# A change to a kernel

A Trainium2 kernel in raw Bass for eight cores. Each change is traced through the code before it is run; then its result is given, and at the end why.

## The inputs

From the reference program:

~~~python
kernel_name = 'mk_seq_postln_d1_jaxref_2048_bd54ba'
def setup_inputs(seed: int = 0):
    np.random.seed(seed)
    _w = jnp.asarray
    def _L0_attn_setup():
        import jax, jax.numpy as jnp
        import numpy as np
        B, T, D = (4, 2048, 2048)
        HS, NH, NG = (128, 16, 4)
        R = NH // NG
        key = jax.random.key(seed)
        ks = jax.random.split(key, 8)
        s = 0.02
        return {'x': jax.random.normal(ks[0], (B, T, D), dtype=jnp.float32), 'WQ': jax.random.normal(ks[1], (HS * NH, D), dtype=jnp.float32) * s, 'bQ': jax.random.normal(ks[2], (HS * NH,), dtype=jnp.float32) * s, 'WK': jax.random.normal(ks[3], (HS * NG, D), dtype=jnp.float32) * s, 'bK': jax.random.normal(ks[4], (HS * NG,), dtype=jnp.float32) * s, 'WV': jax.random.normal(ks[5], (HS * NG, D), dtype=jnp.float32) * s, 'bV': jax.random.normal(ks[6], (HS * NG,), dtype=jnp.float32) * s, 'proj': jax.random.normal(ks[7], (HS * NH, D), dtype=jnp.float32) * s}
    _L0_attn_in = _L0_attn_setup()
    def _L0_ffn_setup():
        import jax, jax.numpy as jnp
        import numpy as np
        HIDDEN = 2048
        INTER = 5632
        B, S = (2, 2048)
        def _ternary(key, shape):
            return jax.random.randint(key, shape, -1, 2).astype(jnp.float32)
        key = jax.random.key(seed)
        ks = jax.random.split(key, 7)
        x = jax.random.normal(ks[0], (B, S, HIDDEN), dtype=jnp.float32)
        gate_w = _ternary(ks[1], (INTER, HIDDEN))
        up_w = _ternary(ks[2], (INTER, HIDDEN))
        down_w = _ternary(ks[3], (HIDDEN, INTER))
        gate_s = jax.random.uniform(ks[4], (INTER,), minval=0.01, maxval=0.1, dtype=jnp.float32)
        up_s = jax.random.uniform(ks[5], (INTER,), minval=0.01, maxval=0.1, dtype=jnp.float32)
        down_s = jax.random.uniform(ks[6], (HIDDEN,), minval=0.01, maxval=0.1, dtype=jnp.float32)
        return {'x': x, 'gate_w': gate_w, 'up_w': up_w, 'down_w': down_w, 'gate_s': gate_s, 'up_s': up_s, 'down_s': down_s}
    _L0_ffn_in = _L0_ffn_setup()
    _d = {
        "L0_attn_x": _L0_attn_in["x"],
        "L0_attn_WQ": _L0_attn_in["WQ"],
        "L0_attn_bQ": _L0_attn_in["bQ"],
        "L0_attn_WK": _L0_attn_in["WK"],
        "L0_attn_bK": _L0_attn_in["bK"],
        "L0_attn_WV": _L0_attn_in["WV"],
        "L0_attn_bV": _L0_attn_in["bV"],
        "L0_attn_proj": _L0_attn_in["proj"],
        "L0_ffn_gate_w": _L0_ffn_in["gate_w"],
        "L0_ffn_up_w": _L0_ffn_in["up_w"],
        "L0_ffn_down_w": _L0_ffn_in["down_w"],
        "L0_ffn_gate_s": _L0_ffn_in["gate_s"],
        "L0_ffn_up_s": _L0_ffn_in["up_s"],
        "L0_ffn_down_s": _L0_ffn_in["down_s"],
    }
    _x0 = _d["L0_attn_x"]
    _d["L0_attn_x"] = jax.random.normal(jax.random.fold_in(jax.random.key(seed), 1), (2, 4096, 2048), dtype=_x0.dtype)
    del _x0
    return _d
~~~

## The kernel

This version passes the check below.

~~~python
import math
import numpy as np
import ml_dtypes
import concourse.bass as bass
import concourse.mybir as mybir
from concourse.bass_utils import run_bass_kernel_spmd
F32 = mybir.dt.float32
BF16 = mybir.dt.bfloat16
AF = mybir.ActivationFunctionType
OP = mybir.AluOpType
AX = mybir.AxisListType
D = 2048
CT = 16
DQ = 512
T = 4096
NQ = 1024
NT = 8
IT = 44
EPS = 1e-5
RSQ = math.sqrt(128.0)
NEG = -1.0e30
BASE = 16512
KB = 1024
class Prog:
    def __init__(self, nc):
        self.nc = nc
        self.sems = {}
        self.cnt = {}
        self.q = {"sync": [], "gpsimd": [], "scalar": [], "tensor": [], "vector": []}
        self.own = {"tensor": "pe", "vector": "ve", "scalar": "se", "gpsimd": "ge"}
    def sem(self, name):
        if name not in self.sems:
            self.sems[name] = self.nc.alloc_semaphore(name)
            self.cnt[name] = 0
        return name
    def op(self, eng, fn, waits=(), inc=True):
        name = self.sem(self.own[eng]) if inc else None
        self.q[eng].append((fn, [w for w in waits if w is not None], name, 1))
        if not inc:
            return None
        self.cnt[name] += 1
        return (name, self.cnt[name])
    def pe(self, fn, waits=(), inc=False):
        return self.op("tensor", fn, waits, inc)
    def ve(self, fn, waits=(), inc=True):
        return self.op("vector", fn, waits, inc)
    def se(self, fn, waits=(), inc=True):
        return self.op("scalar", fn, waits, inc)
    def dma(self, eng, fn, sem, waits=()):
        name = self.sem(sem)
        self.q[eng].append((fn, [w for w in waits if w is not None], name, 16))
        self.cnt[name] += 16
        return (name, self.cnt[name])
    def wait(self, eng, waits):
        self.q[eng].append((None, [w for w in waits if w is not None], None, 0))
    def emit(self):
        with self.nc.Block() as blk:
            for eng, items in self.q.items():
                def body(e, items=items):
                    seen = {}
                    for fn, waits, name, k in items:
                        for s, v in waits:
                            if seen.get(s, 0) < v:
                                e.wait_ge(self.sems[s], v)
                                seen[s] = v
                        if fn is not None:
                            ins = fn(e)
                            if name is not None:
                                ins.then_inc(self.sems[name], k)
                start = {"sync": blk.sync, "gpsimd": blk.gpsimd, "scalar": blk.scalar,
                                 "tensor": blk.tensor, "vector": blk.vector}[eng]
                start(body)
def build_program():
    nc = bass.Bass("TRN2", target_bir_lowering=False)
    def din(name, shape, dt=F32):
        return nc.dram_tensor(name, shape, dt, kind="ExternalInput").ap()
    xT = din("xT", [NT, 128, CT, 512])
    xq = din("xq", [NT, 128, D])
    wkd = din("wkd", [128, CT, DQ])
    wvd = din("wvd", [128, CT, DQ])
    wqd = din("wqd", [CT, 128, 4, DQ])
    prd = din("prd", [4, 4, 128, 4, 512])
    gud = din("gud", [IT, 128, 2, CT, 128])
    dnd = din("dnd", [4, 11, 128, 4, 512])
    bkd = din("bkd", [128, 4])
    bqd = din("bqd", [128, 4, 4])
    bqr = din("bqr", [4, DQ])
    bvr = din("bvr", [1, DQ])
    gsd = din("gsd", [128, IT])
    usd = din("usd", [128, IT])
    dsd = din("dsd", [1, D])
    mskd = din("mskd", [128, 512], BF16)
    idbd = din("idbd", [128, 128], BF16)
    outd = nc.dram_tensor("outd", [NQ, D], F32, kind="ExternalOutput").ap()
    x1fd = nc.dram_tensor("x1fd", [NQ, D], F32, kind="Internal").ap()
    out_r = outd.rearrange("(q p) o -> q p o", p=128)
    x1f_r = x1fd.rearrange("(q p) o -> q p o", p=128)
    x1f_c = x1fd.rearrange("(q p) o -> p q o", p=128)
    def sb(name, shape, dt, kb):
        return nc.alloc_sbuf_tensor_at(name, [128] + shape, dt, offset=BASE + int(kb * KB))
    KV = [80, 88, 96, 104, 112, 120, 24, 16]
    kT = [sb("kT%d" % j, [4, 512], BF16, KV[j]) for j in range(NT)]
    vv = [sb("vv%d" % j, [4, 512], BF16, KV[j] + 4) for j in range(NT)]
    wk = sb("wk", [CT, DQ], BF16, 0)
    wv = sb("wv", [CT, DQ], BF16, 64)
    wqs = sb("wqs", [CT, DQ], BF16, 152)
    xown = sb("xown", [CT, 512], BF16, 16)
    xown4 = [sb("xown4", [CT, 128], BF16, 192), sb("xown5", [CT, 128], BF16, 196)]
    xch = [sb("xch0", [CT, 512], BF16, 32), sb("xch1", [CT, 512], BF16, 48)]
    stg = [sb("stg%d" % i, [4, 512], F32, 168 + 8 * i) for i in range(3)]
    pjs = sb("pjs", [4, D], BF16, 128)
    qT = sb("qT", [4, NQ], BF16, 144)
    qn = sb("qn", [DQ], BF16, 205)
    LSC = [sb("lsc0", [4, 512], F32, 32), sb("lsc1", [3, 512], F32, 40)]
    LPP = [sb("lpp0", [4, 512], BF16, 184), sb("lpp1", [3, 512], BF16, 188)]
    LZN = sb("lzn", [512], BF16, 46)
    USC = sb("usc_", [8, 512], F32, 152)
    UPP = sb("upp", [8, 512], BF16, 184)
    UZN = sb("uzn", [512], BF16, 78)
    x1b = sb("x1b", [D], BF16, 74)
    y1 = [sb("y1%d" % i, [D], F32, kb) for i, kb in enumerate((168, 176, 152, 160))]
    pt = [sb("pt%d" % i, [4, 128], BF16, 192 + i) for i in range(4)]
    zT = [sb("zT%d" % i, [4, 128], BF16, 196 + i) for i in range(4)]
    x1T = [sb("x1T0", [CT, 512], BF16, 0), sb("x1T1", [CT, 512], BF16, 16)]
    gu = [sb("gu%d" % i, [2, CT, 128], BF16, 32 + 8 * i) for i in range(4)]
    hT = [sb("hT0", [IT, 512], BF16, 64), sb("hT1", [IT, 512], BF16, 108)]
    dT = [sb("dT%d" % i, [4, 512], BF16, 152 + 4 * i) for i in range(8)]
    sil = [sb("sil%d" % i, [512], F32, 200 + 2 * i) for i in range(2)]
    y2 = sb("y2", [NT, D], F32, 0)
    x1r = sb("x1r", [NT, 512], F32, 184)
    dsb = [sb("dsb0", [512], F32, 200), sb("dsb1", [512], F32, 202)]
    bvb = sb("bvb", [DQ], F32, 200)
    bqb = sb("bqb", [DQ], F32, 202)
    msk = sb("msk", [512], BF16, 204)
    o = 206.0
    def small(name, shape, dt=F32, size=4):
        nonlocal o
        t = sb(name, shape, dt, o)
        o += -(-math.prod(shape) * size // 32) * 32 / KB
        return t
    gsc = small("gsc", [IT])
    usc = small("usc", [IT])
    bkc = small("bkc", [4])
    bqc = small("bqc", [4])
    bq16 = small("bq16", [4, 4])
    idb = small("idb", [128], BF16, 2)
    mx = small("mx", [2, 8])
    nmx = small("nmx", [NT])
    sm = small("sm", [NT, 2])
    rec = small("rec", [NT])
    st = small("st", [2, 4, 6])
    mv = small("mv", [2, 2])
    ve_ = small("vpe", [2])
    lnv = small("lnv", [2])
    rstd = small("rstd", [2])
    st2 = sb("st2", [NT, 4, 6], F32, 204)
    mv2 = sb("mv2", [NT, 2], F32, 205)
    lv2 = sb("lv2", [NT, 3], F32, 205.25)
    assert o <= 207.8
    bank = [nc.alloc_psum_tensor("pb%d" % i, [128, 512], F32) for i in range(8)]
    bankb = [b[:].bitcast(BF16) for b in bank]
    P = Prog(nc)
    bf = [None] * 8
    t_wk, t_wv = [None] * CT, [None] * CT
    t_x = [[None] * CT for _ in range(NT)]
    def load_piece(dst, src, lo, hi, sem, table, waits=()):
        tk = P.dma("gpsimd", lambda e: e.dma_start(out=dst[:, lo:hi, :], in_=src[:, lo:hi, :]),
                   sem, waits)
        for ct in range(lo, hi):
            table[ct] = tk
    def load_x(j, waits):
        for p in range(4):
            load_piece(xch[j % 2], xT[j], 4 * p, 4 * p + 4, "x%d_%d" % (j % 2, p), t_x[j],
                       waits if p == 0 else ())
    cuts0 = [0, 1, 2, 4, 6, 8, 10, 12, 14, 16]
    for p, (lo, hi) in enumerate(zip(cuts0, cuts0[1:])):
        load_piece(wk, wkd, lo, hi, "wk%d" % p, t_wk)
        load_piece(xch[0], xT[0], lo, hi, "xa%d" % p, t_x[0])
        load_piece(wv, wvd, lo, hi, "wv%d" % p, t_wv)
    load_x(1, [t_x[0][12]])
    t_c = {}
    def const(nm, dst, src, waits=()):
        t_c[nm] = P.dma("sync", lambda e: e.dma_start(out=dst, in_=src), "c_" + nm, waits)
    const("bkc", bkc[:], bkd)
    const("bq16", bq16[:], bqd, [t_x[0][4]])
    for nm, dst, src in (("idb", idb[:], idbd), ("msk", msk[:], mskd), ("gsc", gsc[:], gsd),
                         ("usc", usc[:], usd), ("bvb", bvb[:], bvr.broadcast_to([128, DQ]))):
        const(nm, dst, src)
    const("bqr", stg[0][:], bqr.unsqueeze(0).broadcast_to([128, 4, DQ]), [t_x[1][15]])
    t_bqc = P.ve(lambda e: e.tensor_reduce(bqc[:], bq16[:], axis=AX.X, op=OP.add), [t_c["bq16"]])
    t_stg = [None, None, None]
    t_wq, t_pj = [None] * CT, [None] * 16
    fold_q = []
    def stage(src, table, i, dst, b, gate=None):
        tl = P.dma("sync", lambda e: e.dma_start(out=stg[b][:], in_=src), "stg%d" % b,
                   [t_stg[b], gate])
        fold_q.append((b, tl, table, i, dst))
    def fold():
        b, tl, table, i, dst = fold_q.pop(0)
        t1 = P.ve(lambda e: e.tensor_add(stg[b][:, 0:2, :], stg[b][:, 0:2, :], stg[b][:, 2:4, :]),
                  [tl])
        t_stg[b] = table[i] = P.ve(
            lambda e: e.tensor_add(dst, stg[b][:, 0, :], stg[b][:, 1, :]), [t1])
        return b
    n_wq = n_pj = 0
    def stage_wq(b, gate=None):
        nonlocal n_wq
        i = n_wq
        n_wq += 1
        stage(wqd[i], t_wq, i, wqs[:, i, :], b, gate)
    def stage_pj(b):
        nonlocal n_pj
        i = n_pj
        n_pj += 1
        g, c = i // 4, i % 4
        stage(prd[g, c], t_pj, i, pjs[:, g, c * 512:(c + 1) * 512], b)
    def folds_wq(n):
        for _ in range(n):
            b = fold()
            if n_wq < CT:
                stage_wq(b)
            else:
                stage_pj(b)
    def folds_pj(n):
        for _ in range(n):
            b = fold()
            if n_pj < 16 and not (b == 2 and n_pj >= 9):
                stage_pj(b)
    t_kT = [[None] * 4 for _ in range(NT)]
    t_vv = [None] * 32
    t_own = [None] * 6
    t_qT = [None] * NT
    t_kv = [None] * NT
    def evac_k(j, dq, bk, tm):
        t_kT[j][dq] = bf[bk] = P.se(lambda e: e.activation(
            out=kT[j][:, dq, :], in_=bank[bk][:], func=AF.Identity,
            bias=bkc[:, dq:dq + 1]), [tm, t_c["bkc"]])
    def evac_v(j, sv, bk, tm):
        t_vv[j * 4 + sv] = bf[bk] = P.ve(lambda e: e.tensor_add(
            vv[j][:, sv, :], bank[bk][:], bvb[:]), [tm, t_c["bvb"]])
    def mm_k(j, dq, ct, bk, waits, inc):
        return P.pe(lambda e: e.matmul(
            bank[bk][:], wk[:, ct, dq * 128:(dq + 1) * 128], xch[j % 2][:, ct, :],
            start=(ct == 0), stop=(ct == CT - 1)), waits, inc)
    def mm_v(j, sv, ct, bk, waits, inc):
        return P.pe(lambda e: e.matmul(
            bank[bk][:], xch[j % 2][:, ct, sv * 128:(sv + 1) * 128], wv[:, ct, :],
            start=(ct == 0), stop=(ct == CT - 1)), waits, inc)
    def k_group(j, dq, bk):
        for ct in range(CT):
            tm = mm_k(j, dq, ct, bk, [t_x[j][ct], bf[bk] if ct == 0 else None], ct == CT - 1)
        evac_k(j, dq, bk, tm)
    def v_group(j, sv, bk):
        for ct in range(CT):
            tm = mm_v(j, sv, ct, bk, [t_wv[ct], bf[bk] if ct == 0 else None], ct == CT - 1)
        evac_v(j, sv, bk, tm)
        t_kv[j] = tm
    def k_outer(j):
        for ct in range(CT):
            for dq in range(4):
                tm = mm_k(j, dq, ct, dq, [t_x[j][ct], bf[dq] if ct == 0 else None], ct == CT - 1)
                if ct == CT - 1:
                    evac_k(j, dq, dq, tm)
    def own_copy(j):
        dst = xown[:, :, j * 128:(j + 1) * 128] if j < 4 else xown4[j - 4][:]
        t_own[j] = P.ve(lambda e: e.tensor_copy(dst, xch[j % 2][:, :, 0:128]),
                        [t_x[j][ct] for ct in range(CT)])
    def kv_first():
        for ct in range(CT):
            last = ct == CT - 1
            for dq in range(4):
                tm = mm_k(0, dq, ct, dq, [t_wk[ct], t_x[0][ct]], last)
                if last:
                    evac_k(0, dq, dq, tm)
            for sv in range(4):
                tm = mm_v(0, sv, ct, 4 + sv, [t_wv[ct]], last)
                if last:
                    evac_v(0, sv, 4 + sv, tm)
        t_kv[0] = tm
        own_copy(0)
    def q_batch():
        for ct in range(CT):
            for dq in range(4):
                tm = P.pe(lambda e, ct=ct, dq=dq: e.matmul(
                    bank[dq][:], wqs[:, ct, dq * 128:(dq + 1) * 128], xown[:, ct, :],
                    start=(ct == 0), stop=(ct == CT - 1)),
                    [t_wq[ct], t_own[3], bf[dq]] if ct == 0 else [t_wq[ct]], ct == CT - 1)
                if ct == CT - 1:
                    t_qT[0] = bf[dq] = P.se(lambda e, dq=dq: e.activation(
                        out=qT[:, dq, 0:512], in_=bank[dq][:], func=AF.Identity,
                        bias=bqc[:, dq:dq + 1]), [tm, t_bqc])
        for i in range(1, 4):
            t_qT[i] = t_qT[0]
    t_qn = [None] * NT
    t_qn_free = None
    t_bqb = None
    def q_tile(i, bk):
        src = xown4[i - 4][:] if i < 6 else xch[i % 2][:, :, 0:128]
        for ct in range(CT):
            tm = P.pe(lambda e, ct=ct: e.matmul(
                bank[bk][:], src[:, ct, :], wqs[:, ct, :],
                start=(ct == 0), stop=(ct == CT - 1)),
                [bf[bk], t_wq[CT - 1], t_own[5]] if ct == 0 else (), ct == CT - 1)
        if i > 5:
            t_kv[i] = tm
        t_qn[i] = bf[bk] = P.ve(lambda e: e.tensor_add(qn[:], bank[bk][:], bqb[:]),
                                [tm, t_bqb, t_qn_free])
    def q_turn(i, bk):
        nonlocal t_qn_free
        for dq in range(4):
            tm = P.pe(lambda e, dq=dq: e.transpose(
                bankb[bk][:, dq * 128:(dq + 1) * 128], qn[:, dq * 128:(dq + 1) * 128],
                idb[:]), [bf[bk], t_qn[i], t_c["idb"]] if dq == 0 else (), dq == 3)
        t_qn_free = tm
        t_qT[i] = bf[bk] = P.se(lambda e: e.activation(
            out=qT[:, :, i * 128:(i + 1) * 128],
            in_=bankb[bk][:, 0:512].rearrange("p (d t) -> p d t", d=4), func=AF.Copy), [tm])
    kv_first()
    stage_wq(1, t_x[1][15])
    stage_wq(2)
    for j in range(1, 7):
        load_x(j + 1, [t_kv[j - 1], t_own[j - 1]])
        if j == 1:
            k_outer(j)
        else:
            for dq in range(4):
                k_group(j, dq, dq)
                if j == 6 and dq == 0:
                    q_turn(5, 6)
                    q_tile(4, 4)
                if j == 6 and dq == 1:
                    q_turn(4, 7)
        if j == 6:
            folds_pj(2)
        for sv in range(4):
            v_group(j, sv, 4 + sv)
        if j <= 5:
            own_copy(j)
        if j == 1:
            t = P.ve(lambda e: e.tensor_add(stg[0][:, 0:2, :], stg[0][:, 0:2, :], stg[0][:, 2:4, :]),
                     [t_c["bqr"]])
            t_bqb = t_stg[0] = P.ve(
                lambda e: e.tensor_add(bqb[:], stg[0][:, 0, :], stg[0][:, 1, :]), [t])
            stage_wq(0)
        if j < 5:
            folds_wq([0, 3, 4, 4, 5][j])
        if j == 5:
            folds_pj(3)
            q_batch()
            q_tile(5, 5)
            folds_pj(3)
        if j == 6:
            folds_pj(2)
    order = [3, 2, 1, 0, 7, 6, 5, 4]
    place = {i: m for m, i in enumerate(order)}
    S_BANKS, T_BANKS, Z_BANK = [2, 3], [4, 5, 7], 6
    ns = nt = npt = 0
    t_sc = {}
    t_pp = {}
    t_zn_free = None
    t_pt = [None] * 4
    t_zT = [None] * 4
    t_zTr = [None] * NT
    t_exp = [None] * NT
    t_nm = [None] * NT
    t_z = [None] * NT
    t_zn = [None] * NT
    t_x1b = [None] * NT
    t_xb_free = None
    t_st1 = [None] * NT
    t_xq = [None] * NT
    t_x1T = [None] * NT
    t_stat = [None] * NT
    t_rec = [None] * NT
    t_norm = [None] * NT
    t_n = [None] * NT
    def sc_of(i):
        return (USC, "u") if i > 3 else (LSC[(3 - i) % 2], (3 - i) % 2)
    def pp_of(i):
        return (UPP, "u") if i > 3 else (LPP[(3 - i) % 2], (3 - i) % 2)
    buf1 = [0, 1, 0, 1, 0, 1, 2, 3]
    def load_xq(m):
        i, b = order[m], buf1[m]
        w = [t_st1[order[m - 2]], t_x1b[order[m - 2]]] if 2 <= m < 6 else ([t_stg[b]] if m < 2 else [t_exp[4][-1]])
        t_xq[i] = P.dma("sync", lambda e: e.dma_start(out=y1[b][:], in_=xq[i]), "xq%d" % b,
                        [t for t in w if t is not None])
    def scores(i):
        nonlocal ns
        b = place[i] % 2
        buf, key = sc_of(i)
        for c in range(i, -1, -1):
            bk = S_BANKS[ns % 2]
            ns += 1
            for dq in range(4):
                tm = P.pe(lambda e, c=c, dq=dq, bk=bk: e.matmul(
                    bank[bk][:], qT[:, dq, i * 128:(i + 1) * 128], kT[c][:, dq, :],
                    start=(dq == 0), stop=(dq == 3 and c < i)),
                    [bf[bk], t_qT[i], t_kT[c][3]] if dq == 0 else (), dq == 3 and c < i)
            if c == i:
                tm = P.pe(lambda e, bk=bk: e.matmul(
                    bank[bk][:], idb[:], msk[:], start=False, stop=True), [t_c["msk"], t_c["idb"]], True)
            tv = bf[bk] = P.ve(lambda e, c=c, bk=bk: e.tensor_scalar(
                out=buf[:, i - c, :], in0=bank[bk][:], scalar1=1.0, scalar2=None,
                op0=OP.mult, op1=OP.max, accum_out=mx[:, b, c:c + 1]), [tm, t_sc.get(key)])
        tn = P.ve(lambda e: e.tensor_reduce(
            nmx[:, i:i + 1], mx[:, b, 0:i + 1], axis=AX.X, op=OP.max, negate=True), [tv])
        t_nm[i] = tn
    def softmax(i):
        buf, key = sc_of(i)
        pb, pkey = pp_of(i)
        tn = t_nm[i]
        n = i + 1
        cuts = [(0, (n + 1) // 2, 0), ((n + 1) // 2, n, 1)] if n > 2 else [(0, n, 0)]
        te = []
        for lo, hi, h in cuts:
            te.append(P.se(lambda e, lo=lo, hi=hi, h=h: e.activation(
                out=pb[:, lo:hi, :], in_=buf[:, lo:hi, :], func=AF.Exp,
                bias=nmx[:, i:i + 1], scale=1.0, accum_out=sm[:, i, h:h + 1]), [tn, t_pp.get(pkey)]))
        t_sc[key] = te[-1]
        t_exp[i] = [te[0] if p < cuts[0][1] else te[-1] for p in range(n)]
    def turn_p(i, c):
        nonlocal nt, npt
        pb, pkey = pp_of(i)
        bk = T_BANKS[nt % 3]
        nt += 1
        r = npt % 4
        npt += 1
        for j in range(4):
            tm = P.pe(lambda e, j=j: e.transpose(
                bankb[bk][:, j * 128:(j + 1) * 128], pb[:, i - c, j * 128:(j + 1) * 128], idb[:]),
                [bf[bk], t_exp[i][i - c]] if j == 0 else (), j == 3)
        t_pp[pkey] = tm
        tv = bf[bk] = P.se(lambda e: e.activation(
            out=pt[r][:].rearrange("p j t -> p (j t)"), in_=bankb[bk][:, 0:512], func=AF.Copy),
            [tm, t_pt[r]])
        return r, tv
    def values(i, hooks=None):
        hooks = hooks or {}
        cs = list(range(i, -1, -1))
        ready = {}
        for m in range(len(cs) + 2):
            if m < len(cs):
                ready[m] = turn_p(i, cs[m])
            if m >= 2:
                c = cs[m - 2]
                r, tv = ready[m - 2]
                for j in range(4):
                    first, last = m == 2 and j == 0, m == len(cs) + 1 and j == 3
                    tm = P.pe(lambda e, c=c, r=r, j=j, first=first, last=last: e.matmul(
                        bank[Z_BANK][:], pt[r][:, j, :], vv[c][:, j, :],
                        start=first, stop=last),
                        [tv, t_vv[c * 4 + 3], bf[Z_BANK] if first else None] if j == 0 else (), j == 3)
                t_pt[r] = tm
            if m in hooks:
                hooks[m]()
        t_z[i] = tm
        zn = UZN if i > 3 else LZN
        t_zn[i] = bf[Z_BANK] = P.ve(lambda e: e.tensor_copy(zn[:], bank[Z_BANK][:]),
                                    [tm, t_zn_free])
    def turn_z(i):
        nonlocal nt, t_zn_free
        zn = UZN if i > 3 else LZN
        bk = T_BANKS[nt % 3]
        nt += 1
        for d in range(4):
            tm = P.pe(lambda e, d=d: e.transpose(
                bankb[bk][:, d * 128:(d + 1) * 128], zn[:, d * 128:(d + 1) * 128], idb[:]),
                [bf[bk], t_zn[i]] if d == 0 else (), d == 3)
        t_zn_free = tm
        t_zTr[i] = bf[bk] = P.ve(lambda e: e.tensor_copy(
            zT[i % 4][:].rearrange("p d t -> p (d t)"), bankb[bk][:, 0:512]), [tm, t_zT[i % 4]])
    def reciprocal(i):
        if i > 1:
            t1 = P.ve(lambda e: e.tensor_scalar(
                out=rec[:, i:i + 1], in0=sm[:, i, 0:1], scalar1=sm[:, i, 1:2], scalar2=RSQ,
                op0=OP.add, op1=OP.mult), [t_exp[i][-1]])
        else:
            t1 = P.ve(lambda e: e.tensor_scalar(
                out=rec[:, i:i + 1], in0=sm[:, i, 0:1], scalar1=RSQ, scalar2=None,
                op0=OP.mult), [t_exp[i][-1]])
        t_rec[i] = P.ve(lambda e: e.reciprocal(rec[:, i:i + 1], rec[:, i:i + 1]), [t1])
    def project(i, c, pb):
        b, h = buf1[place[i]], place[i] % 2
        if c == 0:
            reciprocal(i)
        for d in range(4):
            tm = P.pe(lambda e, d=d: e.matmul(
                bank[pb][:], zT[i % 4][:, d, :], pjs[:, d, c * 512:(c + 1) * 512],
                start=(d == 0), stop=(d == 3)),
                [bf[pb], t_zTr[i], t_pj[15]] if d == 0 else (), d == 3)
        ty = bf[pb] = P.ve(lambda e: e.scalar_tensor_tensor(
            out=y1[b][:, c * 512:(c + 1) * 512], in0=bank[pb][:], scalar=rec[:, i:i + 1],
            in1=y1[b][:, c * 512:(c + 1) * 512], op0=OP.mult, op1=OP.add),
            [tm, t_rec[i], t_xq[i]])
        ts = P.ve(lambda e: e.bn_stats(out=st[:, h, c, :], in_=y1[b][:, c * 512:(c + 1) * 512]),
                  [ty])
        t_zT[i % 4] = tm
        if c == 3:
            t1 = P.ve(lambda e: e.bn_aggr(out=mv[:, h, :], in_=st[:, h].rearrange("p a s -> p (a s)")),
                      [ts])
            t_stat[i] = P.ve(lambda e: e.tensor_scalar(
                out=ve_[:, h:h + 1], in0=mv[:, h, 1:2], scalar1=float(EPS), scalar2=None, op0=OP.add),
                [t1])
    def norm_a(i):
        b, h = buf1[place[i]], place[i] % 2
        t1 = P.se(lambda e: e.activation(out=lnv[:, h:h + 1], in_=ve_[:, h:h + 1], func=AF.Ln), [t_stat[i]])
        t1 = P.se(lambda e: e.activation(out=rstd[:, h:h + 1], in_=lnv[:, h:h + 1], func=AF.Exp,
                                         scale=-0.5), [t1])
        t_n[i] = P.ve(lambda e: e.tensor_scalar(
            out=y1[b][:], in0=y1[b][:], scalar1=mv[:, h, 0:1], scalar2=rstd[:, h:h + 1],
            op0=OP.subtract, op1=OP.mult), [t1])
        t_st1[i] = P.dma("sync", lambda e: e.dma_start(out=x1f_r[i], in_=y1[b][:]), "x1f%d" % b, [t_n[i]])
    def norm_b(i):
        m, b = place[i], buf1[place[i]]
        t_x1b[i] = P.se(lambda e: e.activation(out=x1b[:], in_=y1[b][:], func=AF.Copy),
                        [t_n[i], t_xb_free])
        if m + 2 < 6:
            load_xq(m + 2)
    def turn_x1(i):
        nonlocal nt, t_xb_free
        for h in range(2):
            bk = T_BANKS[nt % 3]
            nt += 1
            for d in range(8):
                tm = P.pe(lambda e, d=d, h=h, bk=bk: e.transpose(
                    bankb[bk][:, d * 128:(d + 1) * 128],
                    x1b[:, (h * 8 + d) * 128:(h * 8 + d + 1) * 128], idb[:]),
                    [bf[bk], t_x1b[i]] if d == 0 else (), d == 7)
            src = bankb[bk].rearrange("p (d t) -> p d t", d=8)
            dst = x1T[i // 4][:, h * 8:h * 8 + 8, (i % 4) * 128:(i % 4 + 1) * 128]
            if h == 0:
                ta = bf[bk] = P.se(lambda e, dst=dst, src=src: e.activation(
                    out=dst, in_=src, func=AF.Copy), [tm])
            else:
                tb = bf[bk] = P.ve(lambda e, dst=dst, src=src: e.tensor_copy(dst, src), [tm])
        t_xb_free = tm
        t_x1T[i] = [ta, tb]
    t_gu = [[None, None] for _ in range(IT)]
    t_gu_free = [None] * 4
    gu_at = {}
    ngu = 0
    t_sil = [None] * 2
    t_h = [[None, None] for _ in range(IT)]
    nu = 0
    def load_gu(it, waits=()):
        nonlocal ngu
        s = ngu % 4
        ngu += 1
        gu_at[it] = (s, P.dma("gpsimd", lambda e: e.dma_start(out=gu[s][:], in_=gud[it]),
                              "gu%d" % s, list(waits) + [t_gu_free[s]]))
    def half(it, tch, w, bk, more=()):
        s, tg = gu_at[it]
        xw = [t for i in range(4 * tch, 4 * tch + 4) for t in t_x1T[i]]
        for ct in range(CT):
            tm = P.pe(lambda e, ct=ct: e.matmul(
                bank[bk][:], gu[s][:, w, ct, :], x1T[tch][:, ct, :],
                start=(ct == 0), stop=(ct == CT - 1)),
                [tg, bf[bk]] + xw if ct == 0 else (), ct == CT - 1)
        t_gu_free[s] = tm
        return tm
    def unit(it, tch, gb, ub, more=(), between=()):
        nonlocal nu
        s = nu % 2
        nu += 1
        tm = half(it, tch, 0, gb)
        ta = bf[gb] = P.se(lambda e: e.activation(
            out=sil[s][:], in_=bank[gb][:], func=AF.Silu, scale=gsc[:, it:it + 1]),
            [tm, t_sil[s], t_c["gsc"], *more])
        for fn in between:
            fn()
        tm = half(it, tch, 1, ub)
        t_h[it][tch] = bf[ub] = t_sil[s] = P.ve(lambda e: e.scalar_tensor_tensor(
            out=hT[tch][:, it, :], in0=bank[ub][:], scalar=usc[:, it:it + 1],
            in1=sil[s][:], op0=OP.mult, op1=OP.mult), [tm, ta, t_c["usc"], *more])
    q_tile(6, 1)
    k_group(7, 0, 0)
    q_turn(6, 5)
    scores(3)
    softmax(3)
    folds_pj(2)
    k_group(7, 1, 1)
    k_group(7, 2, 0)
    values(3)
    scores(2)
    softmax(2)
    folds_pj(1)
    turn_z(3)
    k_group(7, 3, 1)
    q_tile(7, 0)
    values(2)
    scores(1)
    softmax(1)
    folds_pj(1)
    turn_z(2)
    q_turn(7, 5)
    v_group(7, 0, 1)
    values(1)
    scores(0)
    softmax(0)
    folds_pj(1)
    turn_z(1)
    v_group(7, 1, 0)
    folds_pj(1)
    v_group(7, 2, 1)
    load_xq(0)
    load_xq(1)
    values(0)
    v_group(7, 3, 0)
    turn_z(0)
    FIRST = 6
    for it in range(4):
        load_gu(it, [t_z[0], t_zn_free, t_kv[7]] if it == 0 else ())
    u_more = [t_vv[31], t_qn[7]]
    def part(i, c, pb):
        return lambda: project(i, c, pb)
    prev = None
    for i, lo in ((7, 3), (6, 2), (5, 1), (4, 0)):
        scores(i)
        if prev is not None:
            turn_x1(lo + 1)
        softmax(i)
        if prev is not None:
            turn_z(prev)
        project(lo, 0, 0)
        project(lo, 1, 1)
        values(i, {1: part(lo, 2, 0), 2: part(lo, 3, 1), i - 1: lambda lo=lo: norm_a(lo),
                   i + 1: lambda lo=lo: norm_b(lo)})
        prev = i
    load_xq(6)
    load_xq(7)
    project(7, 0, 0)
    project(7, 1, 1)
    turn_x1(0)
    project(7, 2, 7)
    project(7, 3, 6)
    turn_z(4)
    unit(0, 0, 0, 1, u_more, [lambda: norm_a(7)])
    norm_b(7)
    load_gu(4)
    project(6, 0, 7)
    project(6, 1, 6)
    unit(1, 0, 0, 1, u_more, [part(6, 2, 7), part(6, 3, 6), lambda: turn_x1(7), lambda: norm_a(6)])
    norm_b(6)
    load_gu(5)
    project(5, 0, 7)
    project(5, 1, 6)
    unit(2, 0, 0, 1, u_more, [part(5, 2, 7), part(5, 3, 6), lambda: turn_x1(6), lambda: norm_a(5)])
    norm_b(5)
    project(4, 0, 7)
    project(4, 1, 6)
    unit(3, 0, 0, 1, u_more, [part(4, 2, 7), part(4, 3, 6), lambda: turn_x1(5), lambda: norm_a(4)])
    norm_b(4)
    unit(4, 0, 0, 1, u_more)
    turn_x1(4)
    unit(5, 0, 0, 1, u_more)
    att_end = [w for i in range(NT) for w in t_x1T[i]] + [t_st1[i] for i in (7, 6, 5, 4)]
    ring = [0, 1, 2, 3, 4, 5, 6, 7]
    nr = 0
    seq = [(2, 1), (3, 1), (4, 1), (5, 1)]
    again = [0, 1]
    for it in range(FIRST, IT):
        seq += [(it, 1), (it, 0)]
        if it in (12, 20):
            seq.append(((it - 12) // 8, 1))
    loads = [s[0] for n, s in enumerate(seq) if n >= 4 and s[1] == 1]
    t_dT = [None] * 44
    t_dT_free = [None] * 44
    def load_dT(s, waits):
        t_dT[s] = P.dma("gpsimd", lambda e: e.dma_start(out=dT[s % 8][:], in_=dnd[s // 11, s % 11]),
                        "dT%d" % (s % 8), waits)
    left = {}
    for it, h in seq:
        left[it] = left.get(it, 0) + 1
    for n, (it, h) in enumerate(seq):
        unit(it, h, ring[nr % 8], ring[(nr + 1) % 8], att_end if n == 0 else ())
        nr += 2
        left[it] -= 1
        if left[it] == 0 and loads:
            load_gu(loads.pop(0))
        if (it, h) == (16, 0):
            for s in range(8):
                load_dT(s, att_end)
    t_ds = [None] * 4
    t_add = [None] * NT
    t_x1r = None
    t_out = []
    gate_end = [t_h[IT - 1][0], t_h[IT - 1][1]]
    def down(ch):
        nonlocal t_x1r
        t_ds[ch] = P.dma("sync", lambda e, ch=ch: e.dma_start(
            out=dsb[ch % 2][:], in_=dsd[:, ch * 512:(ch + 1) * 512].broadcast_to([128, 512])),
            "ds%d" % (ch % 2), [t_add[NT - 1]] if ch >= 2 else gate_end)
        t_x1r = P.dma("sync", lambda e, ch=ch: e.dma_start(
            out=x1r[:], in_=x1f_c[:, :, ch * 512:(ch + 1) * 512]), "x1r",
            [t_st1[i] for i in range(NT)] + (gate_end if ch == 0 else [t_add[NT - 1]]))
        def mm(tt, it, waits, inc):
            s = ch * 11 + it // 4
            return P.pe(lambda e: e.matmul(
                bank[tt][:], hT[tt // 4][:, it, (tt % 4) * 128:(tt % 4 + 1) * 128], dT[s % 8][:, it % 4, :],
                start=(it == 0), stop=(it == IT - 1)), waits, inc)
        cut = 40 if ch < 3 else 12
        tm = None
        for it in range(cut):
            s = ch * 11 + it // 4
            for tt in range(NT):
                hw = t_h[IT - 5] if it == 0 else (t_h[IT - 1] if it == IT - 4 else [])
                tm = mm(tt, it, [t_dT[s], bf[tt] if it == 0 else None, *hw], it % 4 == 3 and tt == NT - 1)
            if it % 4 == 3:
                t_dT_free[s] = tm
                if s + 8 < 44:
                    load_dT(s + 8, [tm])
        t_st = [None] * NT
        for tt in range(NT):
            for it in range(cut, IT):
                s = ch * 11 + it // 4
                hw = t_h[IT - 1] if it == IT - 4 else []
                tm = mm(tt, it, [t_dT[s], *hw] if it % 4 == 0 else (), it == IT - 1)
            t_st[tt] = bf[tt] = P.ve(lambda e, tt=tt: e.scalar_tensor_tensor(
                out=y2[:, tt, ch * 512:(ch + 1) * 512], in0=bank[tt][:], scalar=1.0,
                in1=dsb[ch % 2][:], op0=OP.mult, op1=OP.mult), [tm, t_ds[ch], *(gate_end if ch == 0 else ())])
            if ch == 3:
                ta = P.ve(lambda e, tt=tt: e.tensor_add(
                    y2[:, tt, ch * 512:(ch + 1) * 512], y2[:, tt, ch * 512:(ch + 1) * 512],
                    x1r[:, tt, :]), [t_st[tt], t_x1r])
                tb = P.ve(lambda e, tt=tt: e.bn_stats(
                    out=st2[:, tt, ch, :], in_=y2[:, tt, ch * 512:(ch + 1) * 512]), [ta])
                t1 = P.ve(lambda e, tt=tt: e.bn_aggr(
                    out=mv2[:, tt, :], in_=st2[:, tt].rearrange("p a s -> p (a s)")), [tb])
                t1 = P.ve(lambda e, tt=tt: e.tensor_scalar(
                    out=lv2[:, tt, 0:1], in0=mv2[:, tt, 1:2], scalar1=float(EPS), scalar2=None,
                    op0=OP.add), [t1])
                t1 = P.se(lambda e, tt=tt: e.activation(
                    out=lv2[:, tt, 1:2], in_=lv2[:, tt, 0:1], func=AF.Ln), [t1])
                t1 = P.se(lambda e, tt=tt: e.activation(
                    out=lv2[:, tt, 2:3], in_=lv2[:, tt, 1:2], func=AF.Exp, scale=-0.5), [t1])
                npart = 4 if tt == NT - 1 else 1
                w = D // npart
                for q in range(npart):
                    tn = P.ve(lambda e, tt=tt, q=q, w=w: e.tensor_scalar(
                        out=y2[:, tt, q * w:(q + 1) * w], in0=y2[:, tt, q * w:(q + 1) * w],
                        scalar1=mv2[:, tt, 0:1], scalar2=lv2[:, tt, 2:3],
                        op0=OP.subtract, op1=OP.mult), [t1])
                    t_out.append(P.dma("sync", lambda e, tt=tt, q=q, w=w: e.dma_start(
                        out=out_r[tt][:, q * w:(q + 1) * w], in_=y2[:, tt, q * w:(q + 1) * w]),
                        "out", [tn]))
        s0 = ch * 11 + cut // 4
        for s in range(s0, ch * 11 + 11):
            t_dT_free[s] = tm
            if s + 8 < 44:
                load_dT(s + 8, [tm])
        if ch < 3:
            for tt in range(NT):
                t_add[tt] = P.ve(lambda e, tt=tt: e.tensor_add(
                    y2[:, tt, ch * 512:(ch + 1) * 512], y2[:, tt, ch * 512:(ch + 1) * 512],
                    x1r[:, tt, :]), [t_st[tt], t_x1r])
                P.ve(lambda e, tt=tt: e.bn_stats(
                    out=st2[:, tt, ch, :], in_=y2[:, tt, ch * 512:(ch + 1) * 512]), [t_add[tt]])
    for ch in range(4):
        down(ch)
    P.wait("sync", [t_out[-1]])
    P.emit()
    return nc
def rows(c):
    b, cc = c // 4, c % 4
    return b, (np.arange(NT)[:, None] * 512 + cc * 128 + np.arange(128)[None, :]).reshape(-1)
def kernel(L0_attn_x, L0_attn_WQ, L0_attn_bQ, L0_attn_WK, L0_attn_bK,
           L0_attn_WV, L0_attn_bV, L0_attn_proj, L0_ffn_gate_w, L0_ffn_up_w,
           L0_ffn_down_w, L0_ffn_gate_s, L0_ffn_up_s, L0_ffn_down_s):
    f32 = np.float32
    def arr(a):
        return np.asarray(a, f32)
    def con(a):
        return np.ascontiguousarray(a)
    x = arr(L0_attn_x)
    WQ, WK, WV, proj = arr(L0_attn_WQ), arr(L0_attn_WK), arr(L0_attn_WV), arr(L0_attn_proj)
    wkd = con(WK.reshape(DQ, CT, 128).transpose(2, 1, 0))
    wvd = con(WV.reshape(DQ, CT, 128).transpose(2, 1, 0))
    wqd = con(WQ.reshape(4, DQ, CT, 128).transpose(2, 3, 0, 1))
    prd = con(proj.reshape(4, 4, 128, 4, 512).transpose(1, 3, 2, 0, 4))
    g4 = arr(L0_ffn_gate_w).reshape(IT, 128, CT, 128).transpose(0, 3, 2, 1)
    u4 = arr(L0_ffn_up_w).reshape(IT, 128, CT, 128).transpose(0, 3, 2, 1)
    gud = con(np.stack([g4, u4], axis=2))
    dnd = con(arr(L0_ffn_down_w).reshape(4, 512, 11, 4, 128).transpose(0, 2, 4, 3, 1))
    bQ = arr(L0_attn_bQ)
    shared = dict(
        wkd=wkd, wvd=wvd, wqd=wqd, prd=prd, gud=gud, dnd=dnd,
        bkd=con(arr(L0_attn_bK).reshape(4, 128).T),
        bqd=con(bQ.reshape(4, 4, 128).transpose(2, 1, 0)),
        bqr=con(bQ.reshape(4, DQ)),
        bvr=con(arr(L0_attn_bV).reshape(1, DQ)),
        gsd=con(arr(L0_ffn_gate_s).reshape(IT, 128).T),
        usd=con(arr(L0_ffn_up_s).reshape(IT, 128).T),
        dsd=con(arr(L0_ffn_down_s).reshape(1, D)),
        idbd=np.eye(128, dtype=f32).astype(ml_dtypes.bfloat16))
    in_maps = []
    for c in range(8):
        b, own = rows(c)
        cc = c % 4
        tiles = [cc] + [t for t in range(4) if t != cc]
        xb = x[b].reshape(NT, 4, 128, D)[:, tiles].reshape(NT, 512, CT, 128)
        xTc = con(xb.transpose(0, 3, 2, 1))
        s = np.concatenate([t * 128 + np.arange(128) for t in tiles])
        t = cc * 128 + np.arange(128)
        m = np.where(s[None, :] > t[:, None], f32(NEG), f32(0.0)).astype(ml_dtypes.bfloat16)
        in_maps.append(dict(shared, xT=xTc, xq=con(x[b][own].reshape(NT, 128, D)), mskd=con(m)))
    nc = build_program()
    res = run_bass_kernel_spmd(nc, in_maps, core_ids=list(range(8)))
    outp = np.empty((2, T, D), dtype=f32)
    for c in range(8):
        b, own = rows(c)
        outp[b, own] = np.asarray(res.results[c]["outd"], dtype=f32)
    return outp
~~~

## The check

Each version is built for the chip and then run in the instruction-level simulator with its race detector on. The run must end, and the outputs must be finite and agree with the reference within bounds. A version can fail by a data race, a semaphore race, a deadlock, NaN or inf, wrong values, a read of memory that it has not written, or a refusal by the build. The simulator fills memory that was never written with NaN and refuses most reads of bytes that still belong to an earlier tile.

## Change 1, to the kernel above

~~~diff
--- before.py
+++ after.py
@@ -16,6 +16,7 @@
 NQ = 1024
 NT = 8
 IT = 44
+HI = 6
 EPS = 1e-5
 RSQ = math.sqrt(128.0)
 NEG = -1.0e30
@@ -77,6 +78,7 @@
     xT = din("xT", [NT, 128, CT, 512])
     xq = din("xq", [NT, 128, D])
     wkd = din("wkd", [128, CT, DQ])
+    wknd = din("wknd", [128, 4, D])
     wvd = din("wvd", [128, CT, DQ])
     wqd = din("wqd", [CT, 128, 4, DQ])
     prd = din("prd", [4, 4, 128, 4, 512])
@@ -98,9 +100,10 @@
     x1f_c = x1fd.rearrange("(q p) o -> p q o", p=128)
     def sb(name, shape, dt, kb):
         return nc.alloc_sbuf_tensor_at(name, [128] + shape, dt, offset=BASE + int(kb * KB))
-    KV = [80, 88, 96, 104, 112, 120, 24, 16]
-    kT = [sb("kT%d" % j, [4, 512], BF16, KV[j]) for j in range(NT)]
-    vv = [sb("vv%d" % j, [4, 512], BF16, KV[j] + 4) for j in range(NT)]
+    kT = [sb("kT%d" % j, [4, 512], BF16, 80 + 8 * j) for j in range(HI)]
+    vv = [sb("vv%d" % j, [4, 512], BF16, kb) for j, kb in enumerate((84, 92, 100, 108, 116, 124, 16, 20))]
+    wkn = sb("wkn", [4, D], BF16, 0)
+    qw = sb("qw", [CT, 256], BF16, 24)
     wk = sb("wk", [CT, DQ], BF16, 0)
     wv = sb("wv", [CT, DQ], BF16, 64)
     wqs = sb("wqs", [CT, DQ], BF16, 152)
@@ -111,9 +114,9 @@
     pjs = sb("pjs", [4, D], BF16, 128)
     qT = sb("qT", [4, NQ], BF16, 144)
     qn = sb("qn", [DQ], BF16, 205)
-    LSC = [sb("lsc0", [4, 512], F32, 32), sb("lsc1", [3, 512], F32, 40)]
+    LSC = sb("lsc", [4, 512], F32, 24)
     LPP = [sb("lpp0", [4, 512], BF16, 184), sb("lpp1", [3, 512], BF16, 188)]
-    LZN = sb("lzn", [512], BF16, 46)
+    LZN = sb("lzn", [512], BF16, 191)
     USC = sb("usc_", [8, 512], F32, 152)
     UPP = sb("upp", [8, 512], BF16, 184)
     UZN = sb("uzn", [512], BF16, 78)
@@ -141,6 +144,8 @@
     gsc = small("gsc", [IT])
     usc = small("usc", [IT])
     bkc = small("bkc", [4])
+    bkh = small("bkh", [4, 2], BF16, 2)
+    qb = small("qb", [2])
     bqc = small("bqc", [4])
     bq16 = small("bq16", [4, 4])
     idb = small("idb", [128], BF16, 2)
@@ -212,7 +217,7 @@
         nonlocal n_pj
         i = n_pj
         n_pj += 1
-        g, c = i // 4, i % 4
+        g, c = i % 4, i // 4
         stage(prd[g, c], t_pj, i, pjs[:, g, c * 512:(c + 1) * 512], b)
     def folds_wq(n):
         for _ in range(n):
@@ -224,7 +229,7 @@
     def folds_pj(n):
         for _ in range(n):
             b = fold()
-            if n_pj < 16 and not (b == 2 and n_pj >= 9):
+            if n_pj < 16 and not (b == 2 and n_pj >= 6):
                 stage_pj(b)
     t_kT = [[None] * 4 for _ in range(NT)]
     t_vv = [None] * 32
@@ -318,24 +323,18 @@
     kv_first()
     stage_wq(1, t_x[1][15])
     stage_wq(2)
-    for j in range(1, 7):
+    t_wkn = None
+    for j in range(1, HI):
         load_x(j + 1, [t_kv[j - 1], t_own[j - 1]])
         if j == 1:
             k_outer(j)
         else:
             for dq in range(4):
                 k_group(j, dq, dq)
-                if j == 6 and dq == 0:
-                    q_turn(5, 6)
-                    q_tile(4, 4)
-                if j == 6 and dq == 1:
-                    q_turn(4, 7)
-        if j == 6:
-            folds_pj(2)
+        tk = t_kT[j][3]
         for sv in range(4):
             v_group(j, sv, 4 + sv)
-        if j <= 5:
-            own_copy(j)
+        own_copy(j)
         if j == 1:
             t = P.ve(lambda e: e.tensor_add(stg[0][:, 0:2, :], stg[0][:, 0:2, :], stg[0][:, 2:4, :]),
                      [t_c["bqr"]])
@@ -345,12 +344,14 @@
         if j < 5:
             folds_wq([0, 3, 4, 4, 5][j])
         if j == 5:
+            load_x(7, [t_kv[5], t_own[5]])
+            t_wkn = [P.dma("gpsimd", lambda e, h=h: e.dma_start(
+                out=wkn[:, 2 * h:2 * h + 2, :], in_=wknd[:, 2 * h:2 * h + 2, :]), "wkn%d" % h, [tk])
+                for h in range(2)]
             folds_pj(3)
             q_batch()
             q_tile(5, 5)
             folds_pj(3)
-        if j == 6:
-            folds_pj(2)
     order = [3, 2, 1, 0, 7, 6, 5, 4]
     place = {i: m for m, i in enumerate(order)}
     S_BANKS, T_BANKS, Z_BANK = [2, 3], [4, 5, 7], 6
@@ -363,6 +364,40 @@
     t_zTr = [None] * NT
     t_exp = [None] * NT
     t_nm = [None] * NT
+    t_last_sc = [None] * NT
+    t_qw = t_qb = None
+    t_qw2 = []
+    def query_keys():
+        nonlocal t_qw, t_qb
+        t1 = P.ve(lambda e: e.tensor_copy(bkh[:, :, 0], bkc[:]), [t_c["bkc"]])
+        t_bkh = P.ve(lambda e: e.tensor_sub(bkh[:, :, 1], bkc[:], bkh[:, :, 0]), [t1])
+        for h in range(8):
+            bk = h % 2
+            for d in (2 * h, 2 * h + 1):
+                for g in range(4):
+                    tm = P.pe(lambda e, d=d, g=g, bk=bk: e.matmul(
+                        bank[bk][:, (d % 2) * 256:(d % 2 + 1) * 256],
+                        wkn[:, g, d * 128:(d + 1) * 128], qT[:, g, HI * 128:NQ],
+                        start=(g == 0), stop=(g == 3)),
+                        [bf[bk], *t_wkn, t_qT[6], t_qT[7]] if d % 2 == 0 and g == 0 else (),
+                        d % 2 == 1 and g == 3)
+            dst = qw[:, 2 * h:2 * h + 2, :].rearrange("p d t -> p (d t)")
+            if h % 2 == 0:
+                t_a = bf[bk] = P.se(lambda e, dst=dst, bk=bk: e.activation(
+                    out=dst, in_=bank[bk][:], func=AF.Copy), [tm, t_sc["l"]])
+            else:
+                t_b = bf[bk] = P.ve(lambda e, dst=dst, bk=bk: e.tensor_copy(dst, bank[bk][:]),
+                                    [tm, t_sc["l"]])
+        for i in (6, 7):
+            for g in range(4):
+                tm = P.pe(lambda e, i=i, g=g: e.matmul(
+                    bank[7][:, 2 * (i - HI):2 * (i - HI) + 2], qT[:, g, i * 128:(i + 1) * 128],
+                    bkh[:, g, :], start=(g == 0), stop=(g == 3)),
+                    [bf[7], t_bkh] if i == 6 and g == 0 else (), i == 7 and g == 3)
+        t_qb = bf[7] = P.ve(lambda e: e.tensor_reduce(
+            qb[:], bank[7][:, 0:4].rearrange("p (i h) -> p i h", i=2), axis=AX.X, op=OP.add), [tm])
+        t_qw = t_a
+        t_qw2.append(t_b)
     t_z = [None] * NT
     t_zn = [None] * NT
     t_x1b = [None] * NT
@@ -375,7 +410,7 @@
     t_norm = [None] * NT
     t_n = [None] * NT
     def sc_of(i):
-        return (USC, "u") if i > 3 else (LSC[(3 - i) % 2], (3 - i) % 2)
+        return (USC, "u") if i > 3 else (LSC, "l")
     def pp_of(i):
         return (UPP, "u") if i > 3 else (LPP[(3 - i) % 2], (3 - i) % 2)
     buf1 = [0, 1, 0, 1, 0, 1, 2, 3]
@@ -391,20 +426,30 @@
         for c in range(i, -1, -1):
             bk = S_BANKS[ns % 2]
             ns += 1
-            for dq in range(4):
-                tm = P.pe(lambda e, c=c, dq=dq, bk=bk: e.matmul(
-                    bank[bk][:], qT[:, dq, i * 128:(i + 1) * 128], kT[c][:, dq, :],
-                    start=(dq == 0), stop=(dq == 3 and c < i)),
-                    [bf[bk], t_qT[i], t_kT[c][3]] if dq == 0 else (), dq == 3 and c < i)
+            if c < HI:
+                for dq in range(4):
+                    tm = P.pe(lambda e, c=c, dq=dq, bk=bk: e.matmul(
+                        bank[bk][:], qT[:, dq, i * 128:(i + 1) * 128], kT[c][:, dq, :],
+                        start=(dq == 0), stop=(dq == 3 and c < i)),
+                        [bf[bk], t_qT[i], t_kT[c][3]] if dq == 0 else (), dq == 3 and c < i)
+            else:
+                for ct in range(CT):
+                    tm = P.pe(lambda e, c=c, ct=ct, bk=bk: e.matmul(
+                        bank[bk][:], qw[:, ct, (i - HI) * 128:(i - HI + 1) * 128], xch[c % 2][:, ct, :],
+                        start=(ct == 0), stop=(ct == CT - 1 and c < i)),
+                        [bf[bk], t_qw, *t_qw2, t_x[c][15]] if ct == 0 else (), ct == CT - 1 and c < i)
             if c == i:
                 tm = P.pe(lambda e, bk=bk: e.matmul(
                     bank[bk][:], idb[:], msk[:], start=False, stop=True), [t_c["msk"], t_c["idb"]], True)
             tv = bf[bk] = P.ve(lambda e, c=c, bk=bk: e.tensor_scalar(
-                out=buf[:, i - c, :], in0=bank[bk][:], scalar1=1.0, scalar2=None,
-                op0=OP.mult, op1=OP.max, accum_out=mx[:, b, c:c + 1]), [tm, t_sc.get(key)])
+                out=buf[:, i - c, :], in0=bank[bk][:],
+                scalar1=qb[:, i - HI:i - HI + 1] if c >= HI else 0.0, scalar2=None,
+                op0=OP.add, op1=OP.max, accum_out=mx[:, b, c:c + 1]),
+                [tm, t_sc.get(key), t_qb if c >= HI else None])
         tn = P.ve(lambda e: e.tensor_reduce(
             nmx[:, i:i + 1], mx[:, b, 0:i + 1], axis=AX.X, op=OP.max, negate=True), [tv])
         t_nm[i] = tn
+        t_last_sc[i] = tm
     def softmax(i):
         buf, key = sc_of(i)
         pb, pkey = pp_of(i)
@@ -487,7 +532,7 @@
             tm = P.pe(lambda e, d=d: e.matmul(
                 bank[pb][:], zT[i % 4][:, d, :], pjs[:, d, c * 512:(c + 1) * 512],
                 start=(d == 0), stop=(d == 3)),
-                [bf[pb], t_zTr[i], t_pj[15]] if d == 0 else (), d == 3)
+                [bf[pb], t_zTr[i], t_pj[4 * c + 3]] if d == 0 else (), d == 3)
         ty = bf[pb] = P.ve(lambda e: e.scalar_tensor_tensor(
             out=y1[b][:, c * 512:(c + 1) * 512], in0=bank[pb][:], scalar=rec[:, i:i + 1],
             in1=y1[b][:, c * 512:(c + 1) * 512], op0=OP.mult, op1=OP.add),
@@ -572,50 +617,59 @@
         t_h[it][tch] = bf[ub] = t_sil[s] = P.ve(lambda e: e.scalar_tensor_tensor(
             out=hT[tch][:, it, :], in0=bank[ub][:], scalar=usc[:, it:it + 1],
             in1=sil[s][:], op0=OP.mult, op1=OP.mult), [tm, ta, t_c["usc"], *more])
-    q_tile(6, 1)
-    k_group(7, 0, 0)
-    q_turn(6, 5)
+    v_group(6, 0, 0)
+    q_turn(5, 5)
     scores(3)
     softmax(3)
-    folds_pj(2)
-    k_group(7, 1, 1)
-    k_group(7, 2, 0)
+    q_tile(4, 1)
+    folds_pj(1)
+    v_group(6, 1, 0)
     values(3)
     scores(2)
     softmax(2)
+    q_turn(4, 5)
     folds_pj(1)
+    v_group(6, 2, 1)
     turn_z(3)
-    k_group(7, 3, 1)
-    q_tile(7, 0)
+    v_group(6, 3, 0)
+    folds_pj(1)
     values(2)
     scores(1)
     softmax(1)
+    q_tile(6, 1)
     folds_pj(1)
     turn_z(2)
-    q_turn(7, 5)
-    v_group(7, 0, 1)
+    v_group(7, 0, 0)
+    folds_pj(1)
+    q_turn(6, 5)
     values(1)
+    q_tile(7, 1)
+    folds_pj(1)
     scores(0)
     softmax(0)
-    folds_pj(1)
     turn_z(1)
     v_group(7, 1, 0)
     folds_pj(1)
+    q_turn(7, 5)
     v_group(7, 2, 1)
+    folds_pj(1)
+    values(0)
+    v_group(7, 3, 0)
+    folds_pj(2)
     load_xq(0)
     load_xq(1)
-    values(0)
-    v_group(7, 3, 0)
     turn_z(0)
+    query_keys()
     FIRST = 6
-    for it in range(4):
-        load_gu(it, [t_z[0], t_zn_free, t_kv[7]] if it == 0 else ())
     u_more = [t_vv[31], t_qn[7]]
     def part(i, c, pb):
         return lambda: project(i, c, pb)
     prev = None
     for i, lo in ((7, 3), (6, 2), (5, 1), (4, 0)):
         scores(i)
+        if i == 6:
+            for it in range(4):
+                load_gu(it, [t_last_sc[6]] if it == 0 else ())
         if prev is not None:
             turn_x1(lo + 1)
         softmax(i)
@@ -775,6 +829,7 @@
     WQ, WK, WV, proj = arr(L0_attn_WQ), arr(L0_attn_WK), arr(L0_attn_WV), arr(L0_attn_proj)
     wkd = con(WK.reshape(DQ, CT, 128).transpose(2, 1, 0))
     wvd = con(WV.reshape(DQ, CT, 128).transpose(2, 1, 0))
+    wknd = con(WK.reshape(4, 128, D).transpose(1, 0, 2))
     wqd = con(WQ.reshape(4, DQ, CT, 128).transpose(2, 3, 0, 1))
     prd = con(proj.reshape(4, 4, 128, 4, 512).transpose(1, 3, 2, 0, 4))
     g4 = arr(L0_ffn_gate_w).reshape(IT, 128, CT, 128).transpose(0, 3, 2, 1)
@@ -783,7 +838,7 @@
     dnd = con(arr(L0_ffn_down_w).reshape(4, 512, 11, 4, 128).transpose(0, 2, 4, 3, 1))
     bQ = arr(L0_attn_bQ)
     shared = dict(
-        wkd=wkd, wvd=wvd, wqd=wqd, prd=prd, gud=gud, dnd=dnd,
+        wkd=wkd, wknd=wknd, wvd=wvd, wqd=wqd, prd=prd, gud=gud, dnd=dnd,
         bkd=con(arr(L0_attn_bK).reshape(4, 128).T),
         bqd=con(bQ.reshape(4, 4, 128).transpose(2, 1, 0)),
         bqr=con(bQ.reshape(4, DQ)),
~~~

### Trace

1. The hunks in order.
 - `HI = 6`; new DRAM input `wknd`.
 - SBUF map in KiB: `kT` only for j<6; `vv6` at 16, `vv7` at 20; `wkn` 0-16; `qw` 24-32; one `LSC` 24-32; `LZN` at 191.
 - New smalls `bkh`, `qb`.
 - `stage_pj` order becomes g=i%4, c=i//4; the stg2 cutoff goes from 9 to 6.
 - The chunk loop stops at j=5: `k_group(6..)` and the q_tile/q_turn calls inside it go, and `load_x(7)` and two `wkn` DMAs are added at j=5.
 - `query_keys` is new, on banks 0, 1 and 7.
 - `sc_of` uses key "l"; `scores` reads `qw`/`xch` for c>=6 and adds `qb`; `t_last_sc` is recorded.
 - `project` waits `t_pj[4 * c + 3]`.
 - The middle schedule is rewritten, and the gu loads wait for `t_last_sc[6]`. The host adds `wknd`.

2. Small allocations, in bytes from 206 KiB: gsc 192, usc 192, bkc 32, bkh 32, qb 32, bqc 32, bq16 64, idb 256, mx 64, nmx 32, sm 64, rec 32, st 192, and mv, vpe, lnv, rstd 32 each. The sum is 1344, so o = 207.3125, under the asserted 207.8. The build accepts it.

3. Does stg2 (184-192) still get written after `LPP`/`LZN` take its bytes? Fold k uses buffer [1,2,0][k%3]. The 16 folds of `folds_wq` stage wq3..15 and then pj0 (b2), pj1 (b0), pj2 (b1). The first `folds_pj(3)` stages pj3 (b2), pj4 (b0), pj5 (b1). The second folds pj3 with n_pj=6, so b2 is not staged again; pj6 goes to b0 and pj7 to b1. That last b2 fold sits on Vector before `scores(3)`, and exp 3 waits for the later `t_nm[3]`. The overlay is ordered.

4. Remaining folds: pj6..pj15 are ten. The later calls are 1,1,1,1,1,1,1,1,2, ten in all, the last before `load_xq(0)`. `t_stg[0]` and `t_stg[1]` then hold pj14 and pj15, which gate the y1 loads. In `project`, column c needs pj 4c..4c+3, and Vector tickets are cumulative, so `t_pj[4*c+3]` covers them. Both close.

5. `wkn` over `wk`: the DMA waits `tk = t_kT[5][3]`, a Scalar ticket behind the last matmul of `k_group(5,3)`. No later matmul reads `wk`. The later tenant `x1T0` is evacuated behind PE transposes issued after `query_keys`. Closed.

6. Bytes 16-32: `xown` is read by `q_batch`. The `vv6` evacuation and the `LSC` writes each wait a PE ticket later than `q_batch`. `qw` writes wait `t_sc["l"]`, which is exp 0, the last `LSC` reader. `x1T1` begins at `turn_x1(7)`, after every `values` call. Closed.

7. `xown4` (192-196) is shared with `pt`. `q_tile(4, 1)` is issued before `values(3)`, and the first pt write waits for transposes behind it. `zT` over `xown5` is the same. `qn` alternates strictly: tile 5, turn 5, tile 4, turn 4, tile 6, turn 6, tile 7, turn 7, with `t_qn_free` waited each time. Closed.

8. The removed block is `k_group(6, ...)` and `k_group(7, ...)`. The wait that went with it is in `k_group`: `[t_x[j][ct], bf[bk] if ct == 0 else None]`. `v_group` has only `[t_wv[ct], bf[bk] if ct == 0 else None]`; its matmul reads `xch[j % 2][:, ct, sv * 128:(sv + 1) * 128]`. For j=1..5, `k_outer` or `k_group` runs first on TensorE and waits all four `t_x[j]` pieces, so the bare `v_group` is covered. What covers j=6 now?

9. Tracing j=6. At the top of the j=5 iteration, `load_x(6, [t_kv[4], t_own[4]])` queues four gpsimd DMAs into `xch0`, with semaphores x0_0..x0_3. Loads on these semaphores are j=2, 4, 6 (xch0's first fill uses xa0..xa8), so `t_x[6]` is value 48 on each. TensorE's waits after that point are: `k_group(5)` on x1_p and bf; `v_group(5)` on wv and bf; `q_batch` on `t_wq[ct]`, `t_own[3]`, bf; `q_tile(5,5)` on bf[5], `t_wq[15]`, `t_own[5]`. Then `v_group(6, 0, 0)` waits `t_wv[ct]` and bf[0], the Scalar ticket of `q_batch`. None names x0_p at 48.

10. Could another engine carry it indirectly? Vector's `own_copy(j)` waits `t_x[j]`, but only for j up to 5, so `t_own[5]` proves x1_p and chunk 5. Folds wait on stg semaphores. Scalar waits PE tickets and constants. The gpsimd queue waits `t_kv[5]`, `t_own[5]` and `tk`, none of them a completion of load 6. The following DMAs on that queue do not help: the Trainium skill's "DMA: Bandwidth & Descriptors" states that only the full completion semaphore says the data has landed, and no engine waits for that of a following DMA before `v_group(6, 0, 0)`. The first wait on `t_x[6]` by any engine is `scores(7)` at c=6, through `t_x[c][15]`, much later. The write of chunk 6 and the reads by `v_group(6,0,0)` are therefore unordered.

11. The same holds for chunk 7. `q_tile(6, 1)` reads `xch[0][:, :, 0:128]` and `q_tile(7, 1)` reads `xch[1][:, :, 0:128]`, waiting only `t_own[5]`, `t_wq[15]` and bf. `v_group(7, 0, 0)` reads `xch1` with no x1_p value for load 7. The earliest wait on that is `scores(7)` c=7. Timing probably lets the DMA finish well before these reads, so values may be right, but no semaphore edge exists. The old chunks 4 and 5 would be the stale bytes, so never-written memory is not involved.

12. `scores` at c>=6 waits only `t_x[c][15]`, piece 3 of four on separate semaphores; pieces 0..2 (x*_0..x*_2) are never awaited either.

13. `query_keys` banks: in banks 0/1 two groups of 256 columns run one after the other, each finished before the next start, so cleared bits harm nothing. Bank 7 holds two groups of 2 columns in sequence. Evacuations alternate Scalar and Vector with bf tickets. `qb` is a [P,1] operand awaited through `t_qb`. Both `t_a` and `t_b` are waited by scores. Algebra: q·(WK x + bK) = (WKᵀq)·x + q·bK, with `bkh` splitting the bias into two bf16 parts; values are sound.

14. gu slots at 32-64 replace `xch`; `load_gu` waits `t_last_sc[6]`, whose PE ticket follows the last read of both chunks in `scores(7)` and `scores(6)`. Closed.

15. Weighing: there is no deadlock, since every waited ticket is issued earlier, and the build limits hold. The missing edge between the chunk 6 load and `v_group(6,0,0)` exists on every schedule and comes first, with chunk 7 and the `q_tile` reads behind it. A race detector is forecast to report a PE read of `xch0` against the DMA write.

Verdict before the run: it fails with a data race (chance of passing: 4 in 100).

### Result

The version failed with a data race.

~~~text
RaceCondition: Single-core race (core 0)
READ(xch0_65) without proper synchronization with prior op WRITE(xch0_65) that updates x0_0 to 48, but this READ only waited on x0_0 >= 32. The prior op is SDMA packets on SWDGE queue 0 (qPoolDynamic) engines 0,1,2,3,4,5,6,7,8,9,10,11,12,13,14,15 (#47 on engine 0).
Prior Instruction I-346 :  PL DMACopy out=[dt.bfloat16@xch0_65_set:[[8192, 128], [1, 2048]]] in=[dt.float32@xT_set+6291456:[[8192, 128], [1, 2048]]] queue=qPoolDynamic mode=Copy oob_is_err=True cce_op=AluOpType.bypass single_packet=False ant_dge_precooked=False  update:S[x0_0]+=16
Current Instruction I-2021 :  PE Matmult out=[dt.float32@pb0_set:[[512, 128], [1, 512]]] in=[dt.bfloat16@wv_60_set:[[8192, 128], [1, 512]], dt.bfloat16@xch0_65_set:[[8192, 128], [1, 128]]] start_tensor_calc=True stop_tensor_calc=False tile_size=(128, 128) tile_position=(0, 0) 
~~~

## Trying a fix

Steps 8 and 9 found this fault: I-346 is a piece-0 load of chunk 6, taking x0_0 to 48. I-2021 is the `v_group(6, 0, 0)` matmul on pb0, covered only to 32. Adding `t_x[j][ct]` inside `v_group` also closes step 11 by TensorE order.

~~~diff
--- before.py
+++ after.py
@@ -258,5 +258,5 @@
     def v_group(j, sv, bk):
         for ct in range(CT):
-            tm = mm_v(j, sv, ct, bk, [t_wv[ct], bf[bk] if ct == 0 else None], ct == CT - 1)
+            tm = mm_v(j, sv, ct, bk, [t_wv[ct], t_x[j][ct], bf[bk] if ct == 0 else None], ct == CT - 1)
         evac_v(j, sv, bk, tm)
         t_kv[j] = tm
~~~

TensorE now waits for all four pieces of chunks 6 and 7 in `v_group(6, 0, 0)` and `v_group(7, 0, 0)`, before `q_tile(6, 1)`, `q_tile(7, 1)` and `scores` read them. Both loads depend only on earlier work, so no cycle of waits forms, and no memory is added. The ten remaining folds balance. What remains is a second fault hidden in `query_keys` or the new overlays, which recounting has not shown. Chance of passing: 89 in 100.

The patched version passed the check.

The pass shows that the one added wait is enough in the simulator; the patched version was not run on a chip. It cures the fault: `v_group` now waits for every piece of chunks 6 and 7 before their later TensorE readers. For `j` of 1 to 5 the wait adds no order, because `k_outer` or `k_group` has already made it. Change 1 stays whole, and no further place shows a need for mending.

## Why change 1 failed

The rule that decides is the Trainium skill's (DMA page): only the full completion increment says that the data has landed. A wait on the load's own semaphore must therefore be for at least the value of the load whose bytes are read; an earlier load's count on the same semaphore proves nothing about it.

In the passing kernel the same `v_group` text stood behind `k_group`, which waits for `t_x[j][ct]` on the same in-order queue. Under change 1 a chip has no such edge either, so stale chunk 4 data is possible there.

The trace in hindsight. The forecast of a data race was right. Steps 8 to 10 decided it: the wait lost with `k_group`, the value 48, and no indirect carrier.

One side remark in step 10 is false: "Scalar waits PE tickets and constants". In `q_batch` it also waits for `t_bqc`, a Vector ticket. That ticket comes from a `tensor_reduce` issued before `kv_first()`, so it carries no chunk 6 edge.

The gap of step 11 follows from the printed code, though the first run stopped before it. The patched version does not have it: `v_group(6, 0, 0)` and `v_group(7, 0, 0)` now wait for every piece ahead of those reads. With the patch `t_last_sc[6]` follows the waits for every piece. The pass supports the closings in steps 2 to 7 and 13, and that of step 14 as patched, in the simulator.

To carry over. When a change removes the first consumer of a DMA-loaded buffer, check that the reader which becomes first is still ordered after the load's full semaphore value, for every piece with its own semaphore: for example by its own wait, by an earlier wait on its engine, or by a ticket from an engine that made that wait.
